# A change to a kernel

A Trainium2 kernel in Tile. Each change is traced through the code before it is run; then its result is given, and at the end why.

## The inputs

The reference program's inputs, by name, type and shape:

~~~text
x: float32 [128, 64, 512]
adj: float32 [64, 64]
L0_gnn_Wq: float32 [512, 512]
L0_gnn_bq: float32 [512]
L0_gnn_Wk: float32 [512, 512]
L0_gnn_bk: float32 [512]
L0_gnn_Wv: float32 [512, 512]
L0_gnn_bv: float32 [512]
L1_gnn_Wq: float32 [512, 512]
L1_gnn_bq: float32 [512]
L1_gnn_Wk: float32 [512, 512]
L1_gnn_bk: float32 [512]
L1_gnn_Wv: float32 [512, 512]
L1_gnn_bv: float32 [512]
L1_gnn_Wo: float32 [512, 512]
L1_gnn_bo: float32 [512]
L2_gnn_Wq: float32 [512, 512]
L2_gnn_Wk: float32 [512, 512]
L2_gnn_Wv: float32 [512, 512]
L3_gnn_w_qkv: float32 [512, 1536]
L3_gnn_w_proj: float32 [512, 512]
L3_gnn_b_proj: float32 [512]
L3_gnn_ln_gamma: float32 [512]
L3_gnn_ln_beta: float32 [512]
~~~

## The kernel

This version passes the check below.

~~~python
from contextlib import ExitStack
import heapq
import numpy as np
import concourse.bass as bass
import concourse.tile as tile
from concourse import mybir
from concourse.bass import ts
from concourse.masks import make_identity
from concourse._compat import with_exitstack
F32 = mybir.dt.float32
U16 = mybir.dt.uint16
AF = mybir.ActivationFunctionType
ALU = mybir.AluOpType
AX = mybir.AxisListType
P = 128
G = 64
D = 512
KC = D // P
HD = 64
NT = 4
T = NT * P
H2 = T // 2
LN_EPS = 1e-5
NEG = -1.0e9
MASKED = -1.0e30
QS = HD ** -0.5
W11, W21, W22, WT1, WT2, WT3, WT4 = range(7)
BLOCKS = {1: W11, 2: W21, 3: W22, 4: WT4, 5: WT1, 6: WT2, 7: WT3}
ORDER = (1, 6, 5, 2, 7, 3, 4)
class Engine:
    def __init__(self, plan, name):
        self.plan, self.name = plan, name
    def __getattr__(self, op):
        return lambda *a, **k: self.plan.record(self.name, op, a, k)
class Plan:
    def __init__(self, nc):
        self.nc = nc
        self.steps, self.products = [], []
        self.wrote, self.readers, self.known = {}, {}, {}
        self.group = None
        for e in ("tensor", "vector", "scalar", "gpsimd", "sync"):
            setattr(self, e, Engine(self, e))
    def grains(self, ap):
        key = (ap.tensor.name, ap.offset, ap.ap, ap.dtype)
        if key not in self.known:
            size = 2 if ap.dtype == U16 else 4
            space, dims = str(ap.space).upper(), [(st * size, n) for st, n in ap.ap]
            off = ap.offset * size
            if bass.MemoryType.DRAM in space or "HBM" in space:
                unit, halves = 1024, [0]
            else:
                (row, n), dims = dims[0], dims[1:]
                row = row or 4
                p0, off = divmod(off, row)
                halves = sorted({p0 // G, (p0 + n - 1) // G})
                unit = 4 * D if bass.MemoryType.PSUM in space else (4 if row < 4 * G else 4 * G)
            at = np.array([off])
            for st, n in dims:
                if st and n > 1:
                    k = np.arange(n) if st >= unit else np.unique(np.append(np.arange(0, n, max(1, unit // st)), n - 1))
                    at = np.unique((at[:, None] + k[None, :] * st))
            self.known[key] = [(key[0], h, int(g)) for g in np.unique(at // unit) for h in halves]
        return self.known[key]
    def record(self, eng, op, a, k):
        aps = [v for v in list(a) + list(k.values()) if isinstance(v, bass.AP)]
        reads = {g for v in aps[1:] for g in self.grains(v)}
        writes = set(self.grains(aps[0]))
        step = (eng, [(op, a, k)], reads, writes, *duration(eng, op, aps, a, k))
        if self.group is None:
            self.add(*step)
        elif self.group == []:
            self.group[:] = step
        else:
            g = self.group
            assert g[0] == eng
            g[1].extend(step[1])
            g[2].update(reads)
            g[3].update(writes)
            g[4] += step[4]
            g[5] = max(g[5], step[5])
    def begin(self):
        self.group = []
    def end(self, extra=0):
        g, self.group = self.group, None
        self.add(g[0], g[1], g[2], g[3], g[4] + extra, g[5])
    def add(self, eng, calls, reads, writes, busy, late):
        i = len(self.steps)
        deps = {self.wrote[g] for g in reads | writes if g in self.wrote}
        for g in writes:
            deps |= self.readers.pop(g, set())
            self.wrote[g] = i
        for g in reads:
            self.readers.setdefault(g, set()).add(i)
        deps.discard(i)
        if eng == "tensor":
            self.products.append(i)
        elif eng == "sync" and len(self.products) >= AHEAD:
            deps.add(self.products[-AHEAD])
        self.steps.append((eng, calls, deps, busy, late))
    def order(self):
        n = len(self.steps)
        wait = [len(s[2]) for s in self.steps]
        users = [[] for _ in range(n)]
        for i, s in enumerate(self.steps):
            for d in s[2]:
                users[d].append(i)
        rank = [i - RUSH * any(v.tensor.name.startswith("mm_") for c in s[1] for v in c[1][1:] if isinstance(v, bass.AP)) for i, s in enumerate(self.steps)]
        ready = [0.0] * n
        free = {e: 0.0 for e in ("tensor", "vector", "scalar", "gpsimd", "sync")}
        moved = 0.0
        port = 0.0
        soon = {e: [] for e in free}
        here = {e: [] for e in free}
        for i in range(n):
            if not wait[i]:
                heapq.heappush(soon[self.steps[i][0]], (0.0, rank[i], i))
        out = []
        while len(out) < n:
            best = None
            for e in free:
                while soon[e] and soon[e][0][0] <= free[e]:
                    heapq.heappush(here[e], heapq.heappop(soon[e])[1:])
                if here[e]:
                    at = free[e]
                elif soon[e]:
                    at = soon[e][0][0]
                else:
                    continue
                if best is None or at < best[0]:
                    best = (at, e)
            at, e = best
            if not here[e]:
                while soon[e] and soon[e][0][0] <= at:
                    heapq.heappush(here[e], heapq.heappop(soon[e])[1:])
            i = heapq.heappop(here[e])[1]
            eng, _, _, busy, late = self.steps[i]
            if e == "sync":
                moved = max(moved, at + 1400) + late / 180
                late = moved + 600 - at - busy
            elif e == "vector" and late == PORT:
                busy += max(0.0, free["gpsimd"] - at)
                port = at + busy
            elif e == "gpsimd":
                busy += max(0.0, port - at)
            free[e] = at + busy
            out.append((at, i))
            for u in users[i]:
                same = self.steps[u][0] == e
                ready[u] = max(ready[u], at + busy + (0.0 if same and e != "sync" else late))
                wait[u] -= 1
                if not wait[u]:
                    heapq.heappush(soon[self.steps[u][0]], (ready[u], rank[u], u))
        self.start = {i: at for at, i in out}
        self.span = max(free.values())
        return [i for _, i in sorted(out)]
    def issue(self):
        for i in self.order():
            eng, calls = self.steps[i][:2]
            for op, a, k in calls:
                getattr(getattr(self.nc, eng), op)(*a, **k)
class Ring:
    def __init__(self, pool, bufs):
        self.pool, self.bufs, self.tags = pool, bufs, {}
    def tile(self, shape, dtype, tag, name):
        size = int(np.prod(shape[1:]))
        have, used = self.tags.setdefault(tag, ([], [0]))
        i = used[0] % self.bufs
        used[0] += 1
        if i == len(have):
            have.append(self.pool.tile([shape[0], max(size, 8)], dtype, tag=f"{tag}_{i}", name=f"{tag}_{i}"))
        t = have[i]
        assert t.shape[1] >= size
        dims = "abcde"[: len(shape) - 1]
        if len(dims) == 1:
            return t[:, :size]
        return t[:, :size].rearrange(
            f"p ({' '.join(dims)}) -> p {' '.join(dims)}", **{d: k for d, k in zip(dims, shape[1:])}
        )
PORT = 150.5
RUSH = 60
AHEAD = 16
def duration(eng, op, aps, a, k):
    out = aps[0]
    n = out.free_size()
    if eng == "tensor":
        kdim, m = aps[1].partition_size(), aps[1].free_size()
        if op == "transpose":
            return 109, 200
        pass_ = max(n, P if m > HD else HD) * 0.842
        if m <= HD:
            pass_ = pass_ / (2 if kdim > HD else 4) + 1
        return 2 * pass_, 200
    if eng == "vector":
        n = max([n] + [v.free_size() for v in aps[1:]])
        if op == "bn_stats":
            return 590, 150
        if n <= HD:
            return 120, 150
        if out.dtype == U16:
            return 0.67 * n, PORT
        fixed = {"scalar_tensor_tensor": 140, "tensor_reduce": 100}.get(op, 85)
        two = sum(bass.MemoryType.PSUM not in str(v.space) and v.free_size() > HD for v in aps[1:]) > 1
        return fixed + n * 1.01, PORT if two else 150
    if eng == "scalar":
        own = isinstance(k.get("scale"), bass.AP)
        return max(240 + 0.49 * n, (1.32 if out.dtype == U16 else 1.4 if own else 0.95) * n), 170
    if eng == "gpsimd":
        if n <= HD:
            return (1010 if ALU.pow in a else 310), 120
        return n * (1.82 if n > D else 2.41), 120
    size = (2 if out.dtype == U16 else 4) * n * out.partition_size()
    return 1270 if k.get("transpose") else 520, size
@with_exitstack
def gnn_stack_kernel(
    ctx: ExitStack,
    tc: tile.TileContext,
    x, adj,
    wq0, bq0, wk0, bk0, wv0, bv0,
    wq1, bq1, wk1, bk1, wv1, bv1, wo1, bo1,
    wq2, wk2, wv2,
    wqkv3, wp3, bp3, gam3, bet3,
    out,
):
    nc = tc.nc
    ctx.enter_context(tc.manual_schedule())
    plan = Plan(nc)
    pe, dve, act, gps = plan.tensor, plan.vector, plan.scalar, plan.gpsimd
    NB = x.shape[0] * x.shape[1] // T
    xr = x.rearrange("b n d -> (b n) d").rearrange("(k t p) d -> k t p d", t=NT, p=P)
    outr = out.rearrange("b n d -> (b n) d").rearrange("(k t p) d -> k t p d", t=NT, p=P)
    def pool(name, bufs, **kw):
        return Ring(ctx.enter_context(tc.tile_pool(name=name, bufs=1, **kw)), bufs)
    const, wp, p1, p2, p4, p8, p3 = (
        pool("const", 1), pool("w", 4), pool("p1", 1), pool("p2", 2), pool("p4", 4), pool("p8", 8), pool("p3", 3),
    )
    rows = pool("rows", 3)
    sm = pool("sm", 4)
    dram = ctx.enter_context(tc.tile_pool(name="dram", bufs=1, space=bass.MemoryType.DRAM))
    ps_mm = pool("ps_mm", 3, space=bass.MemoryType.PSUM)
    ps_so = pool("ps_so", 2, space=bass.MemoryType.PSUM)
    ps_t = pool("ps_t", 1, space=bass.MemoryType.PSUM)
    ident = const.tile([P, P], F32, tag="ident", name="ident")
    make_identity(nc, ident)
    ones = const.tile([P, 1], F32, tag="ones", name="ones")
    gps.memset(ones, 1.0)
    mhalf = const.tile([P, 2 * NT], F32, tag="mhalf", name="mhalf")
    gps.memset(mhalf, -0.5)
    def dma(dst, src):
        plan.sync.dma_start(dst, src)
    def col(name, src):
        t = const.tile([P, KC], F32, tag=name, name=name)
        dma(t, src.rearrange("(c p) -> p c", p=P))
        return t
    def row_bc(name, src):
        t = rows.tile([P, D], F32, tag="row", name=name)
        dma(t, src.partition_broadcast(P))
        return t
    state = [
        [dram.tile([NT, P, D], F32, tag=f"x{l}_{k}", name=f"x{l}_{k}") for k in range(NB)]
        for l in range(3)
    ]
    def source(l, k):
        return xr[k] if l == 0 else state[l - 1][k]
    def target(l, k):
        return outr[k] if l == 3 else state[l][k]
    xins = {}
    def load_x(n):
        l, k = divmod(n, NB)
        xins[n] = []
        for t in range(NT):
            xt = p4.tile([P, D], F32, tag="xin", name=f"xin_{n}_{t}")
            dma(xt, source(l, k)[t])
            xins[n].append(xt)
    load_x(0)
    def load_w(name, src):
        w = wp.tile([P, 7, 2, H2], F32, tag="w", name=name)
        b12 = p2.tile([P, 2, H2], F32, tag="b12", name=f"b12_{name}")
        def part(i, j):
            return src[i * H2 : (i + 1) * H2, j * H2 : (j + 1) * H2].rearrange("(c p) f -> p c f", p=P)
        dma(w[:, W11], part(0, 0))
        dma(b12, part(0, 1))
        dma(w[:, W22], part(1, 1))
        dma(w[:, W21], part(1, 0))
        return w, b12
    def sums_w(w, b12, eng):
        tt = eng.tensor_tensor
        tt(w[:, WT1], b12, w[:, W11], ALU.subtract)
        tt(w[:, WT2], w[:, W22], w[:, WT1], ALU.subtract)
        yield 1
        tt(w[:, WT4], w[:, W21], w[:, WT2], ALU.subtract)
        tt(w[:, WT3], w[:, W22], b12, ALU.subtract)
    W = {}
    def weight(name, src, eng=gps):
        got = load_w(name, src)
        W[name] = got[0]
        yield 4
        yield from sums_w(*got, eng)
    def now(gen):
        for _ in gen:
            pass
    first = [load_w("q0", wq0)]
    adj2 = const.tile([P, G], F32, tag="adj2", name="adj2")
    for h in range(2):
        dma(adj2[h * G : (h + 1) * G, :], adj)
    bqc0, bkc0 = col("bq0", bq0), col("bk0", bk0)
    first += [load_w("k0", wk0)]
    bqc1, bkc1, bvc1 = col("bq1", bq1), col("bk1", bk1), col("bv1", bv1)
    mask0, mask1, mask3 = (const.tile([P, G], F32, tag=f"mask{l}", name=f"mask{l}") for l in (0, 1, 3))
    def make_masks():
        dve.tensor_scalar(mask0, adj2, 0.0, NEG / QS, ALU.is_equal, ALU.mult)
        dve.tensor_scalar(mask1, adj2, -1.0, 1.0, ALU.mult, ALU.add)
        dve.tensor_scalar(mask1, mask1, NEG / QS, None, ALU.mult)
        dve.tensor_scalar(mask3, adj2, 0.0, MASKED, ALU.is_equal, ALU.mult)
    R = {"b0": row_bc("b0", bv0)}
    xo_row = {0: "b0", 1: "b1", 3: "bet"}
    a2d = dram.tile([D, D], F32, tag="a2d", name="a2d")
    v2d = dram.tile([D, D], F32, tag="v2d", name="v2d")
    def raw(tag, src, nm):
        t = p1.tile([P, KC, D], F32, tag=tag, name=nm)
        dma(t, src.rearrange("(c p) f -> p c f", p=P))
        return t
    def fold():
        rq, rk = raw("oT", wq2, "rq"), raw("SO", wk2, "rk")
        yield 8
        for dc in range(KC):
            pa = ps_t.tile([P, D], F32, tag="t", name=f"pfa_{dc}")
            plan.begin()
            for ec in range(KC):
                pe.matmul(pa, rq[:, ec, ts(dc, P)], rk[:, ec, :], start=(ec == 0), stop=(ec == KC - 1))
            plan.end()
            f = p2.tile([P, D], F32, tag="z", name=f"fa_{dc}")
            act.copy(f, pa)
            yield 1
            dma(a2d[dc * P : (dc + 1) * P, :], f)
            yield 1
        rv, ro = raw("oT", wv2, "rv"), raw("SO", wo1, "ro")
        yield 8
        for dc in range(KC):
            pt = ps_t.tile([P, D], F32, tag="t", name=f"pft_{dc}")
            plan.begin()
            for ec in range(KC):
                pe.transpose(pt[:, ts(ec, P)], rv[:, ec, ts(dc, P)], ident)
            plan.end()
            f = p2.tile([P, D], F32, tag="z", name=f"ft_{dc}")
            act.copy(f, pt)
            yield 1
            dma(v2d[dc * P : (dc + 1) * P, :], f)
            yield 1
        bvm = p2.tile([P, KC, P], F32, tag="z", name="bvm")
        dve.tensor_copy(bvm, bvc1.unsqueeze(2).to_broadcast([P, KC, P]))
        pb = ps_t.tile([P, D], F32, tag="t", name="pb")
        plan.begin()
        for ec in range(KC):
            pe.matmul(pb, bvm[:, ec, :], ro[:, ec, :], start=(ec == 0), stop=(ec == KC - 1))
        plan.end()
        b1 = row_bc("b1", bo1)
        dve.tensor_tensor(b1, pb, b1, ALU.add)
        R["b1"] = b1
    def pow_mhalf(dst, src, eps, nm):
        n = dst.shape[1]
        t = sm.tile([P, n], F32, tag="ve", name=f"ve_{nm}")
        gps.tensor_scalar(t, src, eps, None, ALU.add)
        gps.tensor_tensor(dst, t, mhalf[:, :n], ALU.pow)
    def stats(mv, t, src, nm):
        st = sm.tile([P, 6], F32, tag="st", name=f"st_{nm}_{t}")
        dve.bn_stats(st, src)
        dve.bn_aggr(mv[:, t, :], st)
    def halves(t):
        return [t[:, 2 * j : 2 * j + 2, i * H2 : (i + 1) * H2] for i in range(2) for j in range(2)]
    hTs, Ss = {}, {}
    ready = set()
    def turn(dst, src, nm):
        zp = p4.tile([P, 2, D], U16, tag="zp", name=f"zp_{nm}")
        dve.tensor_copy(zp, src.bitcast(U16).rearrange("p (f w) -> p w f", w=2))
        hp = p3.tile([P, 2, KC, P], U16, tag="hp", name=f"hp_{nm}")
        plan.sync.dma_start(
            hp.rearrange("p w c t -> p (w c) t"), zp.rearrange("p w f -> p (w f)"), transpose=True
        )
        act.copy(dst.bitcast(U16).rearrange("p c (t w) -> p w c t", w=2), hp)
    def layer_norm(n):
        mv = sm.tile([P, NT, 2], F32, tag="mv", name=f"mv_{n}")
        rs = sm.tile([P, NT], F32, tag="rs", name=f"rs_{n}")
        nb = sm.tile([P, NT], F32, tag="nb", name=f"nb_{n}")
        def scales(at):
            pow_mhalf(rs[:, at], mv[:, at, 1], LN_EPS, f"{n}")
            dve.scalar_tensor_tensor(nb[:, at], mv[:, at, 0], -1.0, rs[:, at], ALU.mult, ALU.mult)
        for t in range(NT):
            stats(mv, t, xins[n][t], f"{n}")
            if n == 0:
                scales(slice(t, t + 1))
            if t % 2:
                yield 1
        if n:
            scales(slice(0, NT))
        yield 2
        hT = p2.tile([P, KC, T], F32, tag="hT", name=f"hT_{n}")
        hTs[n] = hT
        if n == 0:
            for t in range(NT):
                z = xins[n][t]
                act.activation(z, z, AF.Relu, bias=nb[:, t : t + 1], scale=rs[:, t : t + 1])
                pt = ps_t.tile([P, KC, P], F32, tag="t", name=f"pz_{n}_{t}")
                plan.begin()
                for c in range(KC):
                    pe.transpose(pt[:, c, :], z[:, ts(c, P)], ident)
                plan.end()
                act.copy(hT[:, :, ts(t, P)], pt)
        for t in range(NT) if n else ():
            z = xins[n][t]
            act.activation(z, z, AF.Relu, bias=nb[:, t : t + 1], scale=rs[:, t : t + 1])
            turn(hT[:, :, ts(t, P)], z, f"{n}_{t}")
            yield 1
        del xins[n]
        ready.add(("h", n))
        sums_of(n)
    def sums_x(tag, src, nm, eng):
        S = (p2 if tag == "S" else p1).tile([P, 4, 2, H2], F32, tag=tag, name=nm)
        x11, x12, x21, x22 = halves(src)
        tt = eng.tensor_tensor
        tt(S[:, 0], x21, x22, ALU.add)
        tt(S[:, 1], S[:, 0], x11, ALU.subtract)
        tt(S[:, 2], x11, x21, ALU.subtract)
        tt(S[:, 3], x12, S[:, 1], ALU.subtract)
        return {1: x11, 2: x12, 3: S[:, 3], 4: x22, 5: S[:, 0], 6: S[:, 1], 7: S[:, 2]}
    def prod_T(ps, w, xop, first):
        for f in range(2):
            for kc in range(2):
                pe.matmul(
                    ps[:, f * H2 : (f + 1) * H2], w[:, kc, ts(f, P)], xop[:, kc, :],
                    start=(first and f == 0 and kc == 0), stop=True, skip_group_check=True,
                )
    def prod_N(ps, w, xop, first):
        for t in range(2):
            for kc in range(2):
                pe.matmul(
                    ps[:, t * H2 : (t + 1) * H2], xop[:, kc, ts(t, P)], w[:, kc, :],
                    start=(first and t == 0 and kc == 0), stop=True, skip_group_check=True,
                )
    def projection(prod, w, xop, nm, emit):
        banks = {}
        tmp = {}
        def bank(i):
            banks[i] = ps_mm.tile([P, D], F32, tag="mm", name=f"pp{i}_{nm}")
            return banks[i]
        def tmp_tile(tag):
            tmp[tag] = p1.tile([P, D], F32, tag=tag, name=f"{tag}_{nm}")
            return tmp[tag]
        X = {1: 1, 2: 1, 6: 6, 7: 6, 5: 5, 3: 5, 4: 4}
        for i in ORDER:
            home = X[i]
            first = home == i
            ps = bank(home) if first else banks[home]
            plan.begin()
            prod(ps, w[:, BLOCKS[i]], xop()[i], first)
            plan.end()
            if i == 1:
                act.copy(tmp_tile("s1"), ps)
            elif i == 2:
                emit("Y11", ps)
            elif i == 6:
                dve.tensor_tensor(tmp_tile("u2"), ps, tmp["s1"], ALU.add)
                emit("u2", tmp["u2"])
            elif i == 5:
                emit("z5", ps, tmp_tile("z5"))
            elif i == 7:
                dve.tensor_tensor(tmp_tile("u3"), ps, tmp["s1"], ALU.add)
                emit("u3", tmp["u3"])
                emit("Y22", tmp["u3"], tmp["z5"])
            elif i == 4:
                emit("Y21", ps, tmp["u3"])
            elif i == 3:
                emit("Y12", ps, tmp["u2"])
            if i != ORDER[-1]:
                yield
    PLACE = {"Y11": (0, 0), "Y12": (0, 1), "Y21": (1, 0), "Y22": (1, 1)}
    def emit_plain(region):
        def emit(what, a, b=None):
            if what in ("u2", "u3"):
                return
            if what == "z5":
                act.copy(b, a)
                return
            dst = region(*PLACE[what])
            av = a.rearrange("p (u v) -> p u v", u=dst.shape[1])
            if what == "Y11":
                act.copy(dst, av)
                return
            bv = b.rearrange("p (u v) -> p u v", u=dst.shape[1])
            eng = gps if what == "Y22" else dve
            eng.tensor_tensor(dst, av, bv, ALU.add)
        return emit
    def emit_bias(region, bias):
        def emit(what, a, b=None):
            if what in ("u2", "u3"):
                return
            if what == "z5":
                for f in range(2):
                    act.activation(b[:, ts(f, H2)], a[:, ts(f, H2)], AF.Identity, bias=bias[:, 2 + f : 3 + f])
                return
            i, j = PLACE[what]
            dst = region(i, j)
            if what == "Y22":
                gps.tensor_tensor(
                    dst, a.rearrange("p (u v) -> p u v", u=2), b.rearrange("p (u v) -> p u v", u=2), ALU.add
                )
                return
            for f in range(2):
                bf = bias[:, 2 * j + f : 2 * j + f + 1]
                if what == "Y11":
                    act.activation(dst[:, f], a[:, ts(f, H2)], AF.Identity, bias=bf)
                else:
                    dve.scalar_tensor_tensor(dst[:, f], a[:, ts(f, H2)], bf, b[:, ts(f, H2)], ALU.add, ALU.add)
        return emit
    def region_T(t):
        return lambda i, j: t[:, 2 * j : 2 * j + 2, i * H2 : (i + 1) * H2]
    def region_N(t):
        return lambda i, j: t[:, 2 * i : 2 * i + 2, j * H2 : (j + 1) * H2]
    QUARTERS = ((0, 0), (1, 1), (0, 1), (1, 0))
    def half(i):
        return slice(i * G, (i + 1) * G)
    MASKS = {0: mask0, 1: mask1, 3: mask3}
    NS = 2 * KC * 2
    def scores(qT, kT, g, nm):
        pss = ps_so.tile([P, 2, 2, KC, G], F32, tag="so", name=f"pss_{nm}")
        for p in range(2):
            for c in range(KC):
                for h, x in QUARTERS:
                    b = h ^ x
                    at = ts(4 * g + 2 * p + b, G)
                    pe.matmul(
                        pss[half(x), b, p, c, :], qT[half(h), c, at], kT[half(h), c, at], start=True, stop=True
                    )
        return pss
    def attend(n, qT, kT, v, done):
        l = n // NB
        plan.begin()
        psss = [scores(qT, kT, g, f"{n}_{g}") for g in range(2)]
        plan.end(300)
        ss = [p2.tile([P, 2 * KC, 2, G], F32, tag="s", name=f"s_{n}_{g}") for g in range(2)]
        yield 1
        for s, pss in zip(ss, psss):
            for b in range(2):
                dve.tensor_tensor(
                    s[:, :, b, :], pss[:, b].rearrange("p q c j -> p (q c) j"),
                    MASKS[l].unsqueeze(1).to_broadcast([P, 2 * KC, G]), ALU.add,
                )
            sf = s.rearrange("p q b j -> p (q b) j")
            mx = sm.tile([P, NS], F32, tag="mx", name=f"mx_{n}")
            dve.tensor_reduce(mx, sf, AX.X, ALU.max)
            gps.tensor_tensor(sf, sf, mx.unsqueeze(2).to_broadcast([P, NS, G]), ALU.subtract)
            yield 2
        yield 1
        for s in ss:
            sf = s.rearrange("p q b j -> p (q b) j")
            act.activation(sf, sf, AF.Exp, scale=QS)
            sr = sm.tile([P, NS], F32, tag="sr", name=f"sr_{n}")
            dve.tensor_reduce(sr, sf, AX.X, ALU.add)
            dve.reciprocal(sr, sr)
            gps.tensor_tensor(sf, sf, sr.unsqueeze(2).to_broadcast([P, NS, G]), ALU.mult)
            yield 2
        yield 1
        aTs = []
        for s in ss:
            aT = p2.tile([P, 2, KC, P], F32, tag="aT", name=f"aT_{n}")
            aTs.append(aT)
            for p in range(2):
                if n < N - 1:
                    turn(aT[:, p], s[:, p * KC : (p + 1) * KC].rearrange("p c b j -> p (c b j)"), f"a_{n}_{p}")
                else:
                    pt = ps_mm.tile([P, KC, P], F32, tag="mm", name=f"pa_{n}_{p}")
                    plan.begin()
                    for c in range(KC):
                        pe.transpose(pt[:, c, :], s[:, p * KC + c].rearrange("p b j -> p (b j)"), ident)
                    plan.end()
                    act.copy(aT[:, p], pt)
                yield 1
        yield 1
        yield from done(aTs, v)
    def pieces(n, xo):
        l, k = divmod(n, NB)
        for g in range(2):
            at = slice(2 * g, 2 * g + 2)
            if l in (1, 3):
                yield xo[:, at, :], lambda d, at=at: d[at].rearrange("t p d -> p t d")
            else:
                yield xo[:, at, 0:H2], lambda d, at=at: d[at, :, 0:H2].rearrange("t p d -> p t d")
                for y in range(2):
                    yield (
                        xo[half(y), at, H2:],
                        lambda d, at=at, y=y: d[at, half(1 - y), H2:].rearrange("t p d -> p t d"),
                    )
    def store(n, xo):
        l, k = divmod(n, NB)
        for sb, dr in pieces(n, xo):
            dma(dr(target(l, k)), sb)
    xos = {}
    def load_xo(n):
        l, k = divmod(n, NB)
        xos[n] = p2.tile([P, NT, D], F32, tag="xo", name=f"xo_{n}")
        for sb, dr in pieces(n, xos[n]):
            dma(sb, dr(source(l, k)))
        yield 4
        if l in xo_row:
            row = R[xo_row[l]]
            for t in range(NT):
                gps.tensor_tensor(xos[n][:, t, :], xos[n][:, t, :], row, ALU.add)
                if t < NT - 1:
                    yield 1
        ready.add(("xo", n))
    def finish0(n):
        def done(aTs, v):
            assert ("xo", n) in ready and ("v", n) in ready
            plan.begin()
            pos = []
            for g, aT in enumerate(aTs):
                po = ps_so.tile([P, 2, 2, H2], F32, tag="so", name=f"po_{n}_{g}")
                pos.append(po)
                for p in range(2):
                    for c2 in range(2):
                        for h in range(2):
                            for b, y in QUARTERS:
                                j = b ^ y
                                f = c2 * P + h * HD
                                pe.matmul(
                                    po[half(y), j, p, f : f + HD], aT[half(b), p, 2 * j + c2, half(h ^ b)],
                                    v[half(b), 2 * g + p, j * H2 + f : j * H2 + f + HD], start=True, stop=True,
                                )
            plan.end(300)
            yield 1
            for g, po in enumerate(pos):
                for j in range(2):
                    xv = xos[n][:, 2 * g : 2 * g + 2, j * H2 : (j + 1) * H2]
                    dve.tensor_tensor(xv, po[:, j], xv, ALU.add)
            yield 1
            store(n, xos[n])
        return done
    oTs, SOs = {}, {}
    def finish13(n):
        def done(aTs, v):
            assert ("v", n) in ready
            oTs[n] = p1.tile([P, KC, T], F32, tag="oT", name=f"oT_{n}")
            plan.begin()
            pos = []
            for g, aT in enumerate(aTs):
                po = ps_so.tile([P, 2, 2, KC, G], F32, tag="so", name=f"po_{n}_{g}")
                pos.append(po)
                for p in range(2):
                    for c in range(KC):
                        for b, h in QUARTERS:
                            f = c * P + h * HD
                            pe.matmul(
                                po[half(h), b, p, c, :], v[half(b), 2 * g + p, f : f + HD],
                                aT[half(b), p, c, half(h ^ b)], start=True, stop=True,
                            )
            plan.end(300)
            yield 1
            o5 = oTs[n].rearrange("p c (t b i) -> p b t c i", b=2, i=G)
            for g, po in enumerate(pos):
                for b in range(2):
                    act.copy(o5[:, b, 2 * g : 2 * g + 2], po[:, b])
            if n < N - 1:
                yield 1
                SOs[n] = sums_x("SO", oTs[n], f"SO_{n}", gps)
        return done
    def emit_out1(n):
        xo = xos[n]
        reg = region_N(xo)
        def emit(what, a, b=None):
            v2 = lambda t: t.rearrange("p (u v) -> p u v", u=2)
            if what == "u2":
                gps.tensor_tensor(reg(0, 1), reg(0, 1), v2(a), ALU.add)
            elif what == "u3":
                gps.tensor_tensor(reg(1, 0), reg(1, 0), v2(a), ALU.add)
            elif what == "z5":
                act.copy(b, a)
            elif what == "Y11":
                dve.tensor_tensor(reg(0, 0), v2(a), reg(0, 0), ALU.add)
            elif what == "Y12":
                dve.tensor_tensor(reg(0, 1), v2(a), reg(0, 1), ALU.add)
            elif what == "Y21":
                dve.tensor_tensor(reg(1, 0), v2(a), reg(1, 0), ALU.add)
            else:
                gps.tensor_tensor(a, a, b, ALU.add)
                gps.tensor_tensor(reg(1, 1), reg(1, 1), v2(a), ALU.add)
        return emit
    def emit_out3(n, o):
        reg = region_N(o)
        bp = R["bp"]
        def bc(j):
            return bp[:, j * H2 : (j + 1) * H2].unsqueeze(1).to_broadcast([P, 2, H2])
        def emit(what, a, b=None):
            v2 = lambda t: t.rearrange("p (u v) -> p u v", u=2)
            if what == "u2":
                gps.tensor_tensor(v2(a), v2(a), bc(1), ALU.add)
            elif what == "u3":
                gps.tensor_tensor(reg(1, 0), v2(a), bc(0), ALU.add)
            elif what == "z5":
                dve.tensor_tensor(v2(b), v2(a), bc(1), ALU.add)
            elif what == "Y11":
                dve.tensor_tensor(reg(0, 0), v2(a), bc(0), ALU.add)
            elif what == "Y12":
                dve.tensor_tensor(reg(0, 1), v2(a), v2(b), ALU.add)
            elif what == "Y21":
                dve.tensor_tensor(reg(1, 0), v2(a), reg(1, 0), ALU.add)
            else:
                gps.tensor_tensor(reg(1, 1), v2(a), v2(b), ALU.add)
        return emit
    def tail1(n):
        yield 2
        store(n, xos[n])
    def tail3(n, o):
        xo = xos[n]
        mv = sm.tile([P, NT, 2], F32, tag="mv", name=f"mvo_{n}")
        rs = sm.tile([P, NT], F32, tag="rs", name=f"rso_{n}")
        yield 1
        for t in range(NT):
            stats(mv, t, o[:, t, :], f"o{n}")
            gps.tensor_tensor(xo[:, t, :], xo[:, t, :], o[:, t, :], ALU.add)
            yield t % 2
        pow_mhalf(rs, mv[:, :, 1], LN_EPS, f"o{n}")
        yield 1
        for t in range(NT):
            a = p2.tile([P, D], F32, tag="z", name=f"a_{n}_{t}")
            dve.scalar_tensor_tensor(a, o[:, t, :], mv[:, t, 0:1], R["gam"], ALU.subtract, ALU.mult)
            dve.scalar_tensor_tensor(xo[:, t, :], a, rs[:, t : t + 1], xo[:, t, :], ALU.mult, ALU.add)
            yield 1
        yield 1
        store(n, xo)
    def relate(n, hT, gT, v):
        prt = ps_so.tile([P, 2, D], F32, tag="so", name=f"pr_{n}")
        pr = prt[:, 0, : NT * G].rearrange("p (t i) -> p t i", t=NT)
        plan.begin()
        for p in range(NT):
            for kc in range(KC):
                for b in range(2):
                    at = ts(2 * p + b, G)
                    pe.matmul(
                        pr[half(b), p, :], hT[:, kc, at], gT[:, kc, at], start=(kc == 0), stop=(kc == KC - 1)
                    )
        plan.end(300)
        yield 1
        rel = p2.tile([P, NT, G], F32, tag="s", name=f"rel_{n}")
        dve.tensor_tensor(rel, pr, adj2.unsqueeze(1).to_broadcast([P, NT, G]), ALU.mult)
        yield 1
        sq = p2.tile([P, NT, G], F32, tag="aT", name=f"sq_{n}")
        act.activation(sq, rel, AF.Square)
        yield 6
        assert ("xo", n) in ready and ("v", n) in ready
        pqs = prt[:, 1, :NT], prt[:, 0, NT * G : NT * G + NT]
        pos = [ps_so.tile([P, 2, 2, H2], F32, tag="so", name=f"pv_{n}_0")]
        def weigh(g, po):
            for p in range(2):
                for b, y in QUARTERS:
                    j = b ^ y
                    pe.matmul(
                        po[half(y), j, p, :], rel[half(b), 2 * g + p, :],
                        v[half(b), 2 * g + p, j * H2 : (j + 1) * H2], start=True, stop=True,
                    )
        plan.begin()
        for p in range(NT):
            for b, y in QUARTERS:
                pe.matmul(
                    pqs[b ^ y][half(y), p : p + 1], sq[half(b), p, :], ones[half(b), :], start=True, stop=True
                )
        weigh(0, pos[0])
        plan.end(300)
        ss = sm.tile([P, 2, NT], F32, tag="ss", name=f"ss_{n}")
        for j in range(2):
            dve.tensor_copy(ss[:, j], pqs[j])
        pos.append(ps_so.tile([P, 2, 2, H2], F32, tag="so", name=f"pv_{n}_1"))
        plan.begin()
        weigh(1, pos[1])
        plan.end()
        rn = sm.tile([P, 2, NT], F32, tag="rn", name=f"rn_{n}")
        gps.tensor_tensor(rn.rearrange("p j t -> p (j t)"), ss.rearrange("p j t -> p (j t)"), mhalf, ALU.pow)
        yield 1
        for t in range(NT):
            for j in range(2):
                xo = xos[n][:, t, j * H2 : (j + 1) * H2]
                dve.scalar_tensor_tensor(xo, pos[t // 2][:, j, t % 2], rn[:, j, t : t + 1], xo, ALU.mult, ALU.add)
            yield t % 2
        store(n, xos[n])
    clock = [0]
    queue = []
    count = [0]
    def spawn(gen, delay=0):
        heapq.heappush(queue, (clock[0] + delay, count[0], gen))
        count[0] += 1
    def tick():
        while queue and queue[0][0] <= clock[0]:
            at, c, gen = heapq.heappop(queue)
            d = next(gen, None)
            if d is not None:
                heapq.heappush(queue, (clock[0] + d, count[0], gen))
                count[0] += 1
        clock[0] += 1
    def run(proj):
        while True:
            tick()
            if next(proj, "end") == "end":
                return
    def sums_of(n):
        assert ("h", n) in ready
        Ss[n] = sums_x("S", hTs[n], f"S_{n}", dve if n == 0 else gps)
    N = 4 * NB
    now(layer_norm(0))
    for name, got in zip(("q0", "k0"), first):
        W[name] = got[0]
        now(sums_w(*got, dve))
    now(weight("v0", wv0))
    make_masks()
    NAMES = {0: "qkv", 1: "qkv", 2: "av", 3: "qkv"}
    SRC = {
        "q1": wq1, "k1": wk1, "v1": wv1, "o1": wo1,
        "a2": a2d, "v2": v2d,
        "q3": wqkv3[:, 0:D], "k3": wqkv3[:, D : 2 * D], "v3": wqkv3[:, 2 * D :],
        "o3": wp3,
    }
    def want(name):
        spawn(weight(name, SRC[name]))
    pending_out = None
    for n in range(N):
        l, k = divmod(n, NB)
        last = k == NB - 1
        xop = lambda n=n: Ss[n]
        if n == 3 * NB // 16:
            spawn(fold(), 2)
        if l == 0 and k == 9 * NB // 16:
            want("q1")
        if l == 2 and k == NB // 2:
            R["bp"], R["gam"], R["bet"] = row_bc("bp", bp3), row_bc("gam", gam3), row_bc("bet", bet3)
        if n + 1 < N:
            load_x(n + 1)
            spawn(layer_norm(n + 1), 5 if l != 2 else 2)
        if l != 2:
            qT = p1.tile([P, KC, T], F32, tag="qT", name=f"qT_{n}")
            q_emit = emit_bias(region_T(qT), (bqc0, bqc1)[l]) if l < 2 else emit_plain(region_T(qT))
            run(projection(prod_T, W[f"q{l}"], xop, f"q_{n}", q_emit))
            if last and l < 2:
                want(("k1", "a2")[l])
            kT = p1.tile([P, KC, T], F32, tag="kT", name=f"kT_{n}")
            k_emit = emit_bias(region_T(kT), (bkc0, bkc1)[l]) if l < 2 else emit_plain(region_T(kT))
            run(projection(prod_T, W[f"k{l}"], xop, f"k_{n}", k_emit))
            if last and l < 2:
                want(("v1", "v2")[l])
            v = p1.tile([P, NT, D], F32, tag="v", name=f"v_{n}")
            done = finish0(n) if l == 0 else finish13(n)
            if l == 0:
                spawn(load_xo(n), 2)
            spawn(attend(n, qT, kT, v, done), 3)
            run(projection(prod_N, W[f"v{l}"], xop, f"v_{n}", emit_plain(region_N(v))))
            ready.add(("v", n))
            if last and l < 2:
                want(("o1", "q3")[l])
        else:
            gT = p1.tile([P, KC, T], F32, tag="qT", name=f"gT_{n}")
            run(projection(prod_T, W["a2"], xop, f"g_{n}", emit_plain(region_T(gT))))
            if last:
                want("v3")
            v = p1.tile([P, NT, D], F32, tag="v", name=f"v_{n}")
            spawn(relate(n, hTs[n], gT, v), 2)
            spawn(load_xo(n), 2)
            run(projection(prod_N, W["v2"], xop, f"v_{n}", emit_plain(region_N(v))))
            ready.add(("v", n))
            if last:
                want("o3")
        if pending_out is not None:
            m = pending_out
            lm = m // NB
            assert ("xo", m) in ready and m in SOs
            sop = lambda m=m: SOs[m]
            if lm == 1:
                run(projection(prod_N, W["o1"], sop, f"o_{m}", emit_out1(m)))
                spawn(tail1(m))
                if m == 2 * NB - 1:
                    want("k3")
            else:
                o = p1.tile([P, NT, D], F32, tag="kT", name=f"o_{m}")
                run(projection(prod_N, W["o3"], sop, f"o_{m}", emit_out3(m, o)))
                spawn(tail3(m, o))
        pending_out = n if l in (1, 3) else None
        if l in (1, 3):
            spawn(load_xo(n), 4)
        if n == N - 4:
            w12 = p2.tile([P, 2, H2], F32, tag="b12", name="w12")
            dma(w12, wp3[0:H2, H2:].rearrange("(c p) f -> p c f", p=P))
    while queue:
        tick()
    m = N - 1
    o3 = p1.tile([P, NT, D], F32, tag="kT", name="o_last")
    mv = sm.tile([P, NT, 2], F32, tag="mv", name="mv_last")
    rs = sm.tile([P, NT], F32, tag="rs", name="rs_last")
    for t in range(NT):
        ps = ps_mm.tile([P, D], F32, tag="mm", name=f"pl_{t}")
        plan.begin()
        for j in range(2):
            for kc in range(KC):
                w = ((W["o3"][:, W11], w12), (W["o3"][:, W21], W["o3"][:, W22]))[kc // 2][j]
                pe.matmul(
                    ps[:, j * H2 : (j + 1) * H2], oTs[m][:, kc, ts(t, P)], w[:, kc % 2, :],
                    start=(j == 0 and kc == 0), stop=True, skip_group_check=True,
                )
        plan.end()
        o, xo = o3[:, t, :], xos[m][:, t, :]
        dve.tensor_tensor(o, ps, R["bp"], ALU.add)
        stats(mv, t, o, "last")
        at = slice(t, t + 1)
        pow_mhalf(rs[:, at], mv[:, at, 1], LN_EPS, f"last{t}")
        gps.tensor_tensor(xo, xo, o, ALU.add)
        a = p2.tile([P, D], F32, tag="z", name=f"a_last_{t}")
        dve.scalar_tensor_tensor(a, o, mv[:, t, 0:1], R["gam"], ALU.subtract, ALU.mult)
        dve.scalar_tensor_tensor(xo, a, rs[:, at], xo, ALU.mult, ALU.add)
        dma(target(3, NB - 1)[t], xo)
    plan.issue()
_INS = [
    "x", "adj",
    "L0_gnn_Wq", "L0_gnn_bq", "L0_gnn_Wk", "L0_gnn_bk", "L0_gnn_Wv", "L0_gnn_bv",
    "L1_gnn_Wq", "L1_gnn_bq", "L1_gnn_Wk", "L1_gnn_bk", "L1_gnn_Wv", "L1_gnn_bv", "L1_gnn_Wo", "L1_gnn_bo",
    "L2_gnn_Wq", "L2_gnn_Wk", "L2_gnn_Wv",
    "L3_gnn_w_qkv", "L3_gnn_w_proj", "L3_gnn_b_proj", "L3_gnn_ln_gamma", "L3_gnn_ln_beta",
]
_OUTS = [((128, 64, 512), "float32")]
def kernel(**inputs):
    import numpy as _np
    import concourse.bacc as _bacc
    import concourse.tile as _tile
    from concourse import mybir as _mybir
    from concourse.bass_utils import run_bass_kernel_spmd as _run
    nc = _bacc.Bacc("TRN2", target_bir_lowering=False, num_devices=1)
    arrays, args = {}, []
    for name in _INS:
        a = _np.ascontiguousarray(inputs[name])
        arrays[f"in_{name}_dram"] = a
        args.append(nc.dram_tensor(f"in_{name}_dram", a.shape, _mybir.dt.from_np(a.dtype), kind="ExternalInput").ap())
    for i, (shape, dtype) in enumerate(_OUTS):
        dt = _mybir.dt.from_np(_np.dtype(dtype))
        args.append(nc.dram_tensor(f"out_{i}_dram", shape, dt, kind="ExternalOutput").ap())
    with _tile.TileContext(nc) as tc:
        gnn_stack_kernel(tc, *args)
    r = _run(nc, [arrays], core_ids=[0])
    got = tuple(r.results[0][f"out_{i}_dram"] for i in range(len(_OUTS)))
    return got[0]
~~~

## The check

Each version is built for the chip and then run in the instruction-level simulator with its race detector on. The run must end, and the outputs must be finite and agree with the reference within bounds. A version can fail by a data race, a semaphore race, a deadlock, NaN or inf, wrong values, a read of memory that it has not written, or a refusal by the build. The simulator fills memory that was never written with NaN and refuses most reads of bytes that still belong to an earlier tile. Tile gives a tile its slot at its first write; tiles of one tag take their slots in the order in which the code first writes them, while other ready work may be reordered; a deadlock over slots is found when the kernel is built. The race detector takes semaphore waits and drains, with what follows from them, as order. Queue order serves between TensorE's matmuls and transposes, except in the row-tile case below; on another engine it does not order a compute instruction's write after an earlier compute instruction's read, whatever the distance. It also counts as data races, when nothing orders them, two engines on one PSUM bank and 32-partition quadrant, reads included; two matmuls from different row tiles of one tiling mode into one bank and quadrant; and two Pool instructions in which different Q7 cores both read or both write the same 16 partitions, the cores being counted from each operand's start partition. A wait on an engine's compute instruction covers its earlier compute instructions. Most reads of SBUF or PSUM bytes last written under another tensor's name are refused, padding included.

## Change 1, to the kernel above

~~~diff
--- before.py
+++ after.py
@@ -333,29 +333,14 @@
             yield 1
             dma(a2d[dc * P : (dc + 1) * P, :], f)
             yield 1
-        rv, ro = raw("oT", wv2, "rv"), raw("SO", wo1, "ro")
+        rv = raw("oT", wv2, "rv")
         yield 8
-        for dc in range(KC):
-            pt = ps_t.tile([P, D], F32, tag="t", name=f"pft_{dc}")
-            plan.begin()
-            for ec in range(KC):
-                pe.transpose(pt[:, ts(ec, P)], rv[:, ec, ts(dc, P)], ident)
-            plan.end()
-            f = p2.tile([P, D], F32, tag="z", name=f"ft_{dc}")
-            act.copy(f, pt)
+        for ec in range(KC):
+            f = p2.tile([P, KC, P], F32, tag="z", name=f"ft_{ec}")
+            turn(f, rv[:, ec, :], f"v2_{ec}")
             yield 1
-            dma(v2d[dc * P : (dc + 1) * P, :], f)
+            dma(v2d.rearrange("(c p) e -> p c e", p=P)[:, :, ts(ec, P)], f)
             yield 1
-        bvm = p2.tile([P, KC, P], F32, tag="z", name="bvm")
-        dve.tensor_copy(bvm, bvc1.unsqueeze(2).to_broadcast([P, KC, P]))
-        pb = ps_t.tile([P, D], F32, tag="t", name="pb")
-        plan.begin()
-        for ec in range(KC):
-            pe.matmul(pb, bvm[:, ec, :], ro[:, ec, :], start=(ec == 0), stop=(ec == KC - 1))
-        plan.end()
-        b1 = row_bc("b1", bo1)
-        dve.tensor_tensor(b1, pb, b1, ALU.add)
-        R["b1"] = b1
     def pow_mhalf(dst, src, eps, nm):
         n = dst.shape[1]
         t = sm.tile([P, n], F32, tag="ve", name=f"ve_{nm}")
@@ -367,7 +352,7 @@
         dve.bn_aggr(mv[:, t, :], st)
     def halves(t):
         return [t[:, 2 * j : 2 * j + 2, i * H2 : (i + 1) * H2] for i in range(2) for j in range(2)]
-    hTs, Ss = {}, {}
+    hTs, Ss, vs = {}, {}, {}
     ready = set()
     def turn(dst, src, nm):
         zp = p4.tile([P, 2, D], U16, tag="zp", name=f"zp_{nm}")
@@ -399,12 +384,12 @@
             for t in range(NT):
                 z = xins[n][t]
                 act.activation(z, z, AF.Relu, bias=nb[:, t : t + 1], scale=rs[:, t : t + 1])
-                pt = ps_t.tile([P, KC, P], F32, tag="t", name=f"pz_{n}_{t}")
+                pt = ps_mm.tile([P, KC, P], F32, tag="mm", name=f"pz_{n}_{t}")
                 plan.begin()
                 for c in range(KC):
                     pe.transpose(pt[:, c, :], z[:, ts(c, P)], ident)
                 plan.end()
-                act.copy(hT[:, :, ts(t, P)], pt)
+                (dve.tensor_copy if t else act.copy)(hT[:, :, ts(t, P)], pt)
         for t in range(NT) if n else ():
             z = xins[n][t]
             act.activation(z, z, AF.Relu, bias=nb[:, t : t + 1], scale=rs[:, t : t + 1])
@@ -657,7 +642,12 @@
             o5 = oTs[n].rearrange("p c (t b i) -> p b t c i", b=2, i=G)
             for g, po in enumerate(pos):
                 for b in range(2):
-                    act.copy(o5[:, b, 2 * g : 2 * g + 2], po[:, b])
+                    at = o5[:, b, 2 * g : 2 * g + 2]
+                    if n // NB == 1:
+                        bias = bvc1.unsqueeze(1).unsqueeze(3).to_broadcast([P, 2, KC, G])
+                        dve.tensor_tensor(at, po[:, b], bias, ALU.add)
+                    else:
+                        act.copy(at, po[:, b])
             if n < N - 1:
                 yield 1
                 SOs[n] = sums_x("SO", oTs[n], f"SO_{n}", gps)
@@ -726,60 +716,63 @@
             yield 1
         yield 1
         store(n, xo)
-    def relate(n, hT, gT, v):
-        prt = ps_so.tile([P, 2, D], F32, tag="so", name=f"pr_{n}")
-        pr = prt[:, 0, : NT * G].rearrange("p (t i) -> p t i", t=NT)
+    held = []
+    def relate(n, hT=None, gT=None):
+        prt = ps_t.tile([P, D], F32, tag="t", name=f"pr_{n}")
+        pr = prt[:, : NT * G].rearrange("p (t i) -> p t i", t=NT)
+        pq = prt[:, NT * G : NT * G + NT]
+        old = held.pop() if held else None
         plan.begin()
-        for p in range(NT):
-            for kc in range(KC):
+        if old:
+            m, rel, sq, v = old
+            assert ("xo", m) in ready and ("v", m) in ready
+            for p in range(NT):
                 for b in range(2):
-                    at = ts(2 * p + b, G)
-                    pe.matmul(
-                        pr[half(b), p, :], hT[:, kc, at], gT[:, kc, at], start=(kc == 0), stop=(kc == KC - 1)
+                    pe.matmul(pq[half(b), p : p + 1], sq[half(b), p, :], ones[half(b), :], start=True, stop=True)
+            pos = []
+            for g in range(2):
+                po = ps_so.tile([P, 2, 2, H2], F32, tag="so", name=f"pv_{m}_{g}")
+                pos.append(po)
+                for p in range(2):
+                    for b, y in QUARTERS:
+                        j = b ^ y
+                        pe.matmul(
+                            po[half(y), j, p, :], rel[half(b), 2 * g + p, :],
+                            v[half(b), 2 * g + p, j * H2 : (j + 1) * H2], start=True, stop=True,
+                        )
+        if hT is not None:
+            for p in range(NT):
+                for kc in range(KC):
+                    for b in range(2):
+                        at = ts(2 * p + b, G)
+                        pe.matmul(
+                            pr[half(b), p, :], hT[:, kc, at], gT[:, kc, at], start=(kc == 0), stop=(kc == KC - 1)
+                        )
+        plan.end(300)
+        if hT is not None:
+            rel = p2.tile([P, NT, G], F32, tag="s", name=f"rel_{n}")
+            sq = p2.tile([P, NT, G], F32, tag="aT", name=f"sq_{n}")
+            held.append((n, rel, sq, vs[n]))
+        if old:
+            ss = sm.tile([P, 2, NT], F32, tag="ss", name=f"ss_{m}")
+            dve.tensor_copy(ss[:, 0], pq)
+            for b in range(2):
+                dve.tensor_copy(ss[half(b), 1], pq[half(1 - b)])
+            rn = sm.tile([P, 2, NT], F32, tag="rn", name=f"rn_{m}")
+            gps.tensor_tensor(rn.rearrange("p j t -> p (j t)"), ss.rearrange("p j t -> p (j t)"), mhalf, ALU.pow)
+        if hT is not None:
+            dve.tensor_tensor(rel, pr, adj2.unsqueeze(1).to_broadcast([P, NT, G]), ALU.mult)
+            act.activation(sq, rel, AF.Square)
+        yield 1
+        if old:
+            for t in range(NT):
+                for j in range(2):
+                    xo = xos[m][:, t, j * H2 : (j + 1) * H2]
+                    dve.scalar_tensor_tensor(
+                        xo, pos[t // 2][:, j, t % 2], rn[:, j, t : t + 1], xo, ALU.mult, ALU.add
                     )
-        plan.end(300)
-        yield 1
-        rel = p2.tile([P, NT, G], F32, tag="s", name=f"rel_{n}")
-        dve.tensor_tensor(rel, pr, adj2.unsqueeze(1).to_broadcast([P, NT, G]), ALU.mult)
-        yield 1
-        sq = p2.tile([P, NT, G], F32, tag="aT", name=f"sq_{n}")
-        act.activation(sq, rel, AF.Square)
-        yield 6
-        assert ("xo", n) in ready and ("v", n) in ready
-        pqs = prt[:, 1, :NT], prt[:, 0, NT * G : NT * G + NT]
-        pos = [ps_so.tile([P, 2, 2, H2], F32, tag="so", name=f"pv_{n}_0")]
-        def weigh(g, po):
-            for p in range(2):
-                for b, y in QUARTERS:
-                    j = b ^ y
-                    pe.matmul(
-                        po[half(y), j, p, :], rel[half(b), 2 * g + p, :],
-                        v[half(b), 2 * g + p, j * H2 : (j + 1) * H2], start=True, stop=True,
-                    )
-        plan.begin()
-        for p in range(NT):
-            for b, y in QUARTERS:
-                pe.matmul(
-                    pqs[b ^ y][half(y), p : p + 1], sq[half(b), p, :], ones[half(b), :], start=True, stop=True
-                )
-        weigh(0, pos[0])
-        plan.end(300)
-        ss = sm.tile([P, 2, NT], F32, tag="ss", name=f"ss_{n}")
-        for j in range(2):
-            dve.tensor_copy(ss[:, j], pqs[j])
-        pos.append(ps_so.tile([P, 2, 2, H2], F32, tag="so", name=f"pv_{n}_1"))
-        plan.begin()
-        weigh(1, pos[1])
-        plan.end()
-        rn = sm.tile([P, 2, NT], F32, tag="rn", name=f"rn_{n}")
-        gps.tensor_tensor(rn.rearrange("p j t -> p (j t)"), ss.rearrange("p j t -> p (j t)"), mhalf, ALU.pow)
-        yield 1
-        for t in range(NT):
-            for j in range(2):
-                xo = xos[n][:, t, j * H2 : (j + 1) * H2]
-                dve.scalar_tensor_tensor(xo, pos[t // 2][:, j, t % 2], rn[:, j, t : t + 1], xo, ALU.mult, ALU.add)
-            yield t % 2
-        store(n, xos[n])
+                yield t % 2
+            store(m, xos[m])
     clock = [0]
     queue = []
     count = [0]
@@ -818,13 +811,30 @@
     }
     def want(name):
         spawn(weight(name, SRC[name]))
-    pending_out = None
+    pending = []
+    def project(n):
+        if not pending:
+            return
+        m = pending.pop()
+        assert ("xo", m) in ready and m in SOs
+        sop = lambda: SOs[m]
+        if m // NB == 1:
+            run(projection(prod_N, W["o1"], sop, f"o_{m}", emit_out1(m)))
+            spawn(tail1(m))
+            if m == 2 * NB - 1:
+                want("k3")
+        else:
+            ring, tag = (p1, "kT") if m < N - 2 else (wp, "w")
+            o = ring.tile([P, NT, D], F32, tag=tag, name=f"o_{m}")
+            run(projection(prod_N, W["o3"], sop, f"o_{m}", emit_out3(m, o)))
+            spawn(tail3(m, o))
     for n in range(N):
         l, k = divmod(n, NB)
         last = k == NB - 1
         xop = lambda n=n: Ss[n]
         if n == 3 * NB // 16:
             spawn(fold(), 2)
+            R["b1"] = row_bc("b1", bo1)
         if l == 0 and k == 9 * NB // 16:
             want("q1")
         if l == 2 and k == NB // 2:
@@ -832,6 +842,8 @@
         if n + 1 < N:
             load_x(n + 1)
             spawn(layer_norm(n + 1), 5 if l != 2 else 2)
+        if n == 3 * NB:
+            spawn(relate(n), 5)
         if l != 2:
             qT = p1.tile([P, KC, T], F32, tag="qT", name=f"qT_{n}")
             q_emit = emit_bias(region_T(qT), (bqc0, bqc1)[l]) if l < 2 else emit_plain(region_T(qT))
@@ -847,7 +859,9 @@
             done = finish0(n) if l == 0 else finish13(n)
             if l == 0:
                 spawn(load_xo(n), 2)
-            spawn(attend(n, qT, kT, v, done), 3)
+            spawn(attend(n, qT, kT, v, done), 3 if n < N - 1 else 0)
+            if n == N - 1:
+                project(n)
             run(projection(prod_N, W[f"v{l}"], xop, f"v_{n}", emit_plain(region_N(v))))
             ready.add(("v", n))
             if last and l < 2:
@@ -857,29 +871,16 @@
             run(projection(prod_T, W["a2"], xop, f"g_{n}", emit_plain(region_T(gT))))
             if last:
                 want("v3")
-            v = p1.tile([P, NT, D], F32, tag="v", name=f"v_{n}")
-            spawn(relate(n, hTs[n], gT, v), 2)
-            spawn(load_xo(n), 2)
+            v = vs[n] = p1.tile([P, NT, D], F32, tag="v", name=f"v_{n}")
+            spawn(relate(n, hTs[n], gT), 2)
+            spawn(load_xo(n), 6)
             run(projection(prod_N, W["v2"], xop, f"v_{n}", emit_plain(region_N(v))))
             ready.add(("v", n))
             if last:
                 want("o3")
-        if pending_out is not None:
-            m = pending_out
-            lm = m // NB
-            assert ("xo", m) in ready and m in SOs
-            sop = lambda m=m: SOs[m]
-            if lm == 1:
-                run(projection(prod_N, W["o1"], sop, f"o_{m}", emit_out1(m)))
-                spawn(tail1(m))
-                if m == 2 * NB - 1:
-                    want("k3")
-            else:
-                o = p1.tile([P, NT, D], F32, tag="kT", name=f"o_{m}")
-                run(projection(prod_N, W["o3"], sop, f"o_{m}", emit_out3(m, o)))
-                spawn(tail3(m, o))
-        pending_out = n if l in (1, 3) else None
+        project(n)
         if l in (1, 3):
+            pending.append(n)
             spawn(load_xo(n), 4)
         if n == N - 4:
             w12 = p2.tile([P, 2, H2], F32, tag="b12", name="w12")
@@ -887,7 +888,7 @@
     while queue:
         tick()
     m = N - 1
-    o3 = p1.tile([P, NT, D], F32, tag="kT", name="o_last")
+    o3 = wp.tile([P, NT, D], F32, tag="w", name="o_last")
     mv = sm.tile([P, NT, 2], F32, tag="mv", name="mv_last")
     rs = sm.tile([P, NT], F32, tag="rs", name="rs_last")
     for t in range(NT):
~~~

### Trace

1. Hunks in order.
- `fold`: `v2d` is now made by `turn` (tags `z`, `zp`, `hp`) and a strided DMA; `ro`, `bvm`, `pb` go.
- `vs` added; the n=0 transposes move to `ps_mm`, three copies to VectorE.
- `finish13`: layer 1 adds `bvc1` while reading `po`.
- `relate`: one `ps_t` bank holds `pr` and `pq`; block m is finished in call m+1; new partition-crossing copy into `ss`.
- `project(n)`; `o_62` and `o_last` come from ring `w`.
- `b1` is loaded at n=3; extra `relate(48)`; `attend(63)` gets delay 0 with `project` before the v projection; `load_xo` gets delay 6 in layer 2.

NB=16, N=64. Each `Ring` slot is one Tile tile, so Tile orders the accesses as issued; what matters is the recorded order. A projection takes 7 ticks, each tick preceding a product, in order 1,6,5,2,7,3,4.

2. Is `v2d` the same matrix? `rv[t, ec, d] = wv2[ec*128+t, d]`. By its use on `hT`, `turn` gives `f[p,c,t] = src[t, c*128+p]`. The DMA writes `v2d[c*128+p, ec*128+t] = wv2[ec*128+t, c*128+p]`, the transpose as before; ec=0..3 fill all 512 columns in 512-byte runs. `f` has 512 elements, the size of `z`. All DMA transposes are issued from `plan.sync`, one stream. The removed `pb` block takes with it the waits on `ro`, `bvm` and `pb`, which no longer exist.

3. Bias. `po[half(h), b, p, c]` holds feature `c*128+h*64+d` at partition `h*64+d`, and `bvc1[p,c] = bv1[c*128+p]`. The broadcast [P,1,KC,1]→[P,2,KC,G] matches `at` (t, c, i). The normalised rows sum to 1, and adding bv before Wo equals the removed `bv·Wo` term. One PSUM input only; `col("bv1")` writes `bvc1` at the start. Ring `rows`: b0→0, b1→1, bp→2, gam→0, bet→1 at n=40; the last read of `b1` is in `load_xo(31)`, during n=32.

4. n=0: four `mm` tiles on three slots; t=3 reuses slot 0 after its `act.copy`. Each bank has one reader engine per use. Only the ring phase shifts.

5. Is `v_m` overwritten before the deferred read? `v` is one slot (`p1`). `spawn(relate(n,...), 2)` at clock c runs at tick c+2, after products 1 and 6, which write only `s1` and `u2` (`emit_plain` returns on "u2"). The first write to `v` is "Y11", product 2, after tick c+3. The read is recorded first, and `Plan.add` makes the write depend on the readers of those grains. For m=47, `relate(48)` runs inside the q projection, two projections ahead of `v_48`.

6. Asserts and `xo` slots in layer 2. `load_xo(n)` fires at c+6, the last tick of the v projection, and is ready at c+10. `relate(n+1)` runs at c+16, for n=32 at c+23; `relate(48)` at c+7+5 = c+12. Both pass. `relate(n)` stores `xo_{n-1}` at c+5; `xo_n` takes the slot of `xo_{n-2}`, stored one trip earlier. At n=33 that slot is `xo_31`, stored by `tail1(31)` two ticks into n=33's g projection. The store of block 47 lands in `state[2][15]`, first loaded at n=62.

7. `rel`, `sq` (two slots each). `rel_{n}` is written after the group that reads `rel_{n-1}`, in the other slot. At n=32: `attend(31)` starts at a+3, reads `s` up to a+17, `aT` at a+19 and `po` at a+20; `relate(32)` runs at a+14+7+2 = a+23. `attend(48)` writes `s` long after `relate(48)`. No live slot is taken.

8. Bank `ps_t`. `pq[half(b), p]` uses row tile b and writes partitions half b, so each quadrant sees one row tile of the 64-row mode. The `pr` matmuls follow in the same bank with K=128, a different tiling mode and different columns (0–255 against 256–259), outside the stated race rule. Does their `start=True` destroy `pq`? The Trainium skill, "PSUM — Partial Sum Buffer", states that it clears written-bits over bank × quadrants and leaves the data readable; `pq` is never accumulated. The `pr` groups of b=0 and b=1 lie in different quadrants, and p runs in sequence, so no open group loses its bits. All of `relate`'s readers of this bank are VectorE; `Square` reads SBUF `rel`. For `po`, bank j half y always has b = j^y, one row tile each; two `so` slots are taken per call and read at c+3..c+4, before the next call.

9. `ss`. The old content at [half y, j] was the norm of graph j^y. New: `ss[:,0]` half y is graph y; `ss[half(b),1] = pq[half(1-b)]` is graph 1^b. The values agree. The copy reads 64 partitions from 64 and writes from 0, and the reverse. The Trainium skill, "VectorE: DVE Perf Modes", treats input and output start quadrants separately and names a refusal only for two SBUF inputs; this copy has one PSUM input. An explicit permission for a 64-partition shift the Trainium skill does not say, so a small doubt stays.

10. Ring `w`, four slots: q0 0, k0 1, v0 2, q1 3, k1 0, v1 1, o1 2, a2 3, v2 0, q3 1, k3 2, v3 3, o3 0. `o_62` takes slot 1 (q3) and `o_last` slot 2 (k3), both last read before `project(63)`. `v3` and `o3` stay live. 2048 ≤ 3584 meets the size assert; no space is added.

11. Asserts of the early `project(63)`, m=62. With n=62's v projection at a: `SOs[62]` at a+21; `load_xo(62)` starts at a+18 and is ready at a+25; the call comes at c = a+28. `kT_63` is read by `scores` at c and no longer shares a slot with `o_62`. The second `project(63)` finds `pending` empty.

12. Do the `pa` tiles of `attend(63)` steal a live `mm` bank? The yields 1,2,2,1,2,2,1 put the four transposes at c+11..c+14, and the v projection covers c+7..c+13. It takes A (product 1), B (6), C (5).
- Product 2 and "Y11" finish A after tick c+10; c+11 takes A.
- Product 7 and `u3` finish B; c+12 takes B.
- Product 3 and "Y12" finish C; c+13 takes C.
- Product 4 takes A with `start`, after the copy of the first `pa`; c+14 takes B.

Each bank is dead when taken. `done` runs at c+16, after `ready.add(("v",63))`, and overwrites `oT` after the o projection's reads (c..c+6). `load_xo(63)` reuses `xo_61`, stored during n=63's earlier projections, and drains before the final loop.

13. No fault follows from the printed lines. The riskiest accesses are the single-slot `v` read, closed by the delay 2 in `spawn(relate(n, hTs[n], gT), 2)`, and the `mm` reuse of step 12, closed by the delay 0 count. Residual doubts, in rank: a refusal of the partition-shifting copy, then a bank conflict counted between `pq` and `pr`. The forecast is a pass.

Verdict before the run: it passes the check (chance of passing: 76 in 100).

### Result

The version passed the check.

## Why change 1 passed

A near version failed with a data race:

~~~text
PsumBankConflict: PSUM bank conflict (core 0): PE WRITE(t_0_231) and the earlier PE WRITE(t_0_231) both use PSUM bank 7, partitions 64-95, and nothing orders them: the earlier instruction is PE instruction #7390 and engine PE is only synchronized with PE instructions through #7376. PSUM collision: two Tensor Engine matmuls from different row tiles (stationary operands at SBUF partitions 64 and 0, tiling mode 64x64) write the same PSUM bank quadrant (partitions 64-127 and 64-127) without ordering. The PE array runs different row tiles of one tiling mode concurrently; on trn2 this is NRT error 1004 (PSUM_COLLISION) at 4 or more fp32 columns per matmul and silently wrong sums at 1-2 columns.
[cut]
~~~

From that version to this one:

~~~diff
--- before.py
+++ after.py
@@ -721,5 +721,5 @@
         prt = ps_t.tile([P, D], F32, tag="t", name=f"pr_{n}")
         pr = prt[:, : NT * G].rearrange("p (t i) -> p t i", t=NT)
-        pqs = [prt[:, NT * G + NT * j : NT * G + NT * (j + 1)] for j in range(2)]
+        pq = prt[:, NT * G : NT * G + NT]
         old = held.pop() if held else None
         plan.begin()
@@ -728,8 +728,6 @@
             assert ("xo", m) in ready and ("v", m) in ready
             for p in range(NT):
-                for b, y in QUARTERS:
-                    pe.matmul(
-                        pqs[b ^ y][half(y), p : p + 1], sq[half(b), p, :], ones[half(b), :], start=True, stop=True
-                    )
+                for b in range(2):
+                    pe.matmul(pq[half(b), p : p + 1], sq[half(b), p, :], ones[half(b), :], start=True, stop=True)
             pos = []
             for g in range(2):
@@ -758,6 +756,7 @@
         if old:
             ss = sm.tile([P, 2, NT], F32, tag="ss", name=f"ss_{m}")
-            for j in range(2):
-                dve.tensor_copy(ss[:, j], pqs[j])
+            dve.tensor_copy(ss[:, 0], pq)
+            for b in range(2):
+                dve.tensor_copy(ss[half(b), 1], pq[half(1 - b)])
             rn = sm.tile([P, 2, NT], F32, tag="rn", name=f"rn_{m}")
             gps.tensor_tensor(rn.rearrange("p j t -> p (j t)"), ss.rearrange("p j t -> p (j t)"), mhalf, ALU.pow)
~~~

The tightest place is the column-norm matmuls in `relate`. In the passing kernel they ran over `QUARTERS` into `pqs = prt[:, 1, :NT], prt[:, 0, NT * G : NT * G + NT]`: two banks, so the bank of `pqs[b ^ y]`, half `y` met a single row tile `b`. The change moves `prt` to `ps_t.tile([P, D], F32, tag="t", ...)`, 512 fp32, one bank. The near version kept `QUARTERS` there. `QUARTERS` holds (1, 1) and then (0, 1): stationary `sq` at partitions 64 and 0, both writing partitions 64-127, at columns 256+p and 260+p of that bank. This fits the message ("partitions 64 and 0, tiling mode 64x64", "64-127 and 64-127", tile `t_0_231`); the source lines are not named, but no other matmul of that version writes a `t` tile from a 64-partition stationary operand.

The rule: two TensorE writes from different row tiles of one tiling mode into one bank and quadrant, with nothing ordering them, collide, whatever the columns. The message and the Trainium skill, "PSUM — Partial Sum Buffer", agree, including silently wrong sums at 1-2 columns, and these outputs are one column wide.

The line that holds is `pe.matmul(pq[half(b), p : p + 1], sq[half(b), p, :], ...)`: each half has one row tile. `dve.tensor_copy(ss[half(b), 1], pq[half(1 - b)])` restores the crossed norms. That copy on a chip: not run.

The trace in hindsight. Step 8 decided it: "each quadrant sees one row tile of the 64-row mode", the property the near version lacked. It did not note that the old `QUARTERS` form had been protected by two banks. The tick counts of steps 5, 7, 11 and 12 and the slot lists of steps 3 and 10 recount. Step 9 left the partition-shifting copy unproved; the pass shows that the build accepts it and that the simulator's values agree. The pass also shows that the checker counts no conflict between `pq` and the K=128 `pr` matmuls. Neither point is settled for the chip (not run). Step 13 ranked the bank below the `v` read and `mm` reuse.

To carry over. When a change packs PSUM outputs that sat in separate banks into one bank, list for each matmul its stationary start partition and output partitions, and check that no bank and quadrant is written by two row tiles of one tiling mode with nothing ordering them; disjoint columns do not separate them.
